# A change to a kernel

A Trainium2 kernel in Tile. Each change is traced through the code before it is run; then its result is given, and at the end why.

## The inputs

From the reference program:

~~~python
kernel_name = 'mk_decoder_postln_d4_seqx_r8_d1dc69'
~~~

The reference program's inputs, by name, type and shape:

~~~text
x: float32 [8, 128, 128]
ctx_1024: float32 [8, 128, 128]
mask_Bx1xSxS2_bk1: bool [8, 1, 128, 128]
L0_attn_Wk: float32 [128, 128]
L0_attn_Wv: float32 [128, 128]
L0_attn_Wr: float32 [128, 128]
L0_attn_time_decay: float32 [128]
L0_attn_time_first: float32 [128]
L0_xattn_gamma_media: float32 [128]
L0_xattn_beta_media: float32 [128]
L0_xattn_gamma_lat: float32 [128]
L0_xattn_beta_lat: float32 [128]
L0_xattn_Wq: float32 [128, 1024]
L0_xattn_bq: float32 [1024]
L0_xattn_Wkv: float32 [128, 2048]
L0_xattn_bkv: float32 [2048]
L0_xattn_Wo: float32 [1024, 128]
L0_xattn_bo: float32 [128]
L0_ffn_router_w: float32 [8, 128]
L0_ffn_w13: float32 [8, 128, 512]
L0_ffn_w2: float32 [8, 256, 128]
L1_attn_rot_w: float32 [3, 128]
L1_attn_scale: float32 [1]
L1_attn_bias: float32 []
L1_xattn_Wq: float32 [128, 128]
L1_xattn_bq: float32 [128]
L1_xattn_Wk: float32 [128, 128]
L1_xattn_bk: float32 [128]
L1_xattn_Wv: float32 [128, 128]
L1_xattn_bv: float32 [128]
L1_xattn_Wo: float32 [128, 128]
L1_xattn_bo: float32 [128]
L1_ffn_w_gate: float32 [384, 128]
L1_ffn_w_up: float32 [384, 128]
L1_ffn_w_down: float32 [128, 384]
L2_attn_mix_k: float32 [1, 1, 128]
L2_attn_mix_v: float32 [1, 1, 128]
L2_attn_mix_r: float32 [1, 1, 128]
L2_attn_W_key: float32 [128, 128]
L2_attn_W_value: float32 [128, 128]
L2_attn_W_receptance: float32 [128, 128]
L2_attn_W_output: float32 [128, 128]
L2_attn_time_decay: float32 [16]
L2_attn_time_first: float32 [16]
L2_xattn_wq: float32 [128, 128]
L2_xattn_bq: float32 [128]
L2_xattn_wk: float32 [128, 128]
L2_xattn_bk: float32 [128]
L2_xattn_wv: float32 [128, 128]
L2_xattn_bv: float32 [128]
L2_xattn_wo: float32 [128, 128]
L2_xattn_bo: float32 [128]
L2_ffn_ln1_w: float32 [128]
L2_ffn_ln2_w: float32 [128]
L2_ffn_wq: float32 [128, 128]
L2_ffn_wk: float32 [128, 64]
L2_ffn_wv: float32 [128, 64]
L2_ffn_wo: float32 [128, 128]
L2_ffn_router_w: float32 [128, 8]
L2_ffn_w_gate: float32 [8, 128, 448]
L2_ffn_w_up: float32 [8, 128, 448]
L2_ffn_w_down: float32 [8, 448, 128]
L3_attn_A_log: float32 [64]
L3_attn_WB: float32 [64, 128]
L3_attn_WC: float32 [128, 64]
L3_attn_D: float32 [128]
L3_attn_Wg: float32 [64, 128]
L3_attn_bg: float32 [64]
L3_attn_Wout: float32 [128, 128]
L3_attn_bout: float32 [128]
L3_attn_gamma: float32 [128]
L3_attn_beta: float32 [128]
L3_ffn_router_w: float32 [160, 128]
L3_ffn_expert_bias: float32 [160]
L3_ffn_w_gate: float32 [160, 64, 128]
L3_ffn_w_down: float32 [160, 128, 64]
L3_ffn_w_gate_shared: float32 [64, 128]
L3_ffn_w_down_shared: float32 [128, 64]
~~~

## The kernel

This version passes the check below. Parts that the changes do not touch are left out, as marked.

~~~python
from contextlib import ExitStack, nullcontext
import numpy as np
import concourse.bass as bass
import concourse.tile as tile
from concourse import bass_isa, mybir
from concourse._compat import with_exitstack
F32 = mybir.dt.float32
BF16 = mybir.dt.bfloat16
U8 = mybir.dt.uint8
U32 = mybir.dt.uint32
I32 = mybir.dt.int32
AF = mybir.ActivationFunctionType
ALU = mybir.AluOpType
AX = mybir.AxisListType
PSUM = bass.MemoryType.PSUM
DRAM = bass.MemoryType.DRAM
P = 128
B = 8
T = 128
D = 128
NT = B * T
NH = 16
HD = 8
FMAX = float(np.finfo(np.float32).max)
FMIN = float(np.finfo(np.float32).tiny)
ROUND = 12582912.0
MASKED = -3.0e38
SCALE0 = float(np.float32(P ** -0.5))
RSQRT8 = float(np.float32(1.0) / np.sqrt(np.float32(8.0)))
CONST = {}
# ... lines 31 to 37 stand in the diff
    ("causal", 128),
    ("cos", 128),
    ("sin", 128),
    ("tri", 64),
    ("tidx", 128),
    ("ones", 128),
    ("below", 80),
    ("index", 1),
):
    CONST[_name] = (_at, _at + _n)
    _at += _n
# ... lines 49 to 51 left out
for _name, _n in (
# ... lines 53 to 57 left out
    ("bq0", 8),
    ("bk0", 8),
    ("bv0", 8),
    ("rot_c", 3),
    ("rot_s", 3),
    ("scale1", 1),
    ("bias1", 1),
    ("bq1", 1),
    ("bk1", 1),
    ("bq2", 1),
    ("bk2", 1),
# ... lines 69 to 76 stand in the diff
    ("beta3", 1),
    ("a_log", 1),
    ("bg", 1),
):
    VEC[_name] = (_at, _at + _n)
    _at += _n
NVEC = _at
ROW = {}
_at = 0
for _name, _n in (
    ("bo0", 128),
# ... lines 88 to 93 left out
    ("bv2", 128),
    ("bo2", 128),
# ... lines 96 to 102 left out
SQUARE = [
    "L0k", "L0r", "L0v",
    "x1q", "x1k", "x1v", "x1o",
    "a2k", "a2v", "a2r", "a2o",
# ... lines 107 to 133 left out
UP_BY = ((mybir.EngineType.Pool, 0, 6), (mybir.EngineType.DVE, 6, 8))
DOWN_BY = (
    (mybir.EngineType.SP, 0, 3), (mybir.EngineType.Activation, 3, 6),
    (mybir.EngineType.Pool, 6, 7), (mybir.EngineType.DVE, 7, 8),
# ... lines 138 to 141 left out
def tile_decoder(
# ... lines 143 to 151 left out
    rows: bass.AP,
# ... lines 153 to 162 left out
):
# ... lines 164 to 166 left out
    work = ctx.enter_context(tc.tile_pool(name="work", bufs=3))
    small = ctx.enter_context(tc.tile_pool(name="small", bufs=6))
    before_l3 = ctx.enter_context(ExitStack())
    stream = before_l3.enter_context(tc.tile_pool(name="stream", bufs=5))
    mid = before_l3.enter_context(tc.tile_pool(name="mid", bufs=1))
    third = before_l3.enter_context(tc.tile_pool(name="third", bufs=1))
    ps_tr = ctx.enter_context(tc.tile_pool(name="ps_tr", bufs=2, space=PSUM))
    ps_out = ctx.enter_context(tc.tile_pool(name="ps_out", bufs=2, space=PSUM))
    banks = ctx.enter_context(ExitStack())
    def two_pools():
        nonlocal ps_mm, ps_sc
        ps_mm = banks.enter_context(tc.tile_pool(name="ps_mm", bufs=2, space=PSUM))
        ps_sc = banks.enter_context(tc.tile_pool(name="ps_sc", bufs=2, space=PSUM))
    ps_mm = ps_sc = None
    two_pools()
    dram = ctx.enter_context(tc.tile_pool(name="dram", bufs=1, space=DRAM))
    xT0 = state.tile([P, NT], F32, tag="xT", name="xT_in")
# ... lines 184 to 213 left out
    def cst(name):
        a, b = CONST[name]
        return const_sb[:, a:b]
    def vec(name, n=P, at=0, cols=1):
        a = VEC[name][0] + at
        return vec_sb[:n, a : a + cols]
# ... lines 220 to 222 left out
    def sq(name):
        return sq_sb[:, SQUARE.index(name), :]
# ... lines 225 to 245 left out
    def tile_of(pool, tag, shape=None, bufs=None):
        return pool.tile(shape or [P, NT], F32, tag=tag, name=tag, bufs=bufs)
    turn = [0]
    def copy(dst, src):
        turn[0] += 1
        if turn[0] % 2:
            nc.vector.tensor_copy(dst, src)
        else:
            nc.scalar.copy(dst, src)
    def mm(dst, lhsT, rhs, start=True, stop=True):
        nc.tensor.matmul(dst, lhsT, rhs, start=start, stop=stop)
    def half(ap, i):
        return ap[:, i * 512 : (i + 1) * 512]
    def tok(ap, b):
        return ap[:, b * T : (b + 1) * T]
    def spread(ap, n):
        return ap.unsqueeze(2).to_broadcast([ap.shape[0], ap.shape[1], n])
    def repeat(ap, n):
        return ap.unsqueeze(1).to_broadcast([ap.shape[0], n, ap.shape[1]])
    def project(lhsT, rhs, evac, m=P):
        for i in range(2):
            ps = ps_mm.tile([P, 512], F32, tag="mm", name="ps_proj")
            mm(ps[:m], lhsT, half(rhs, i))
            evac(i, ps[:m])
    def to_T(src, evac):
        ps = ps_tr.tile([P, 4, P], F32, tag="tr", name="ps_T")
# ... lines 272 to 280 left out
    def normed(dst, src):
        mv = small.tile([P, 4, 2], F32, tag="ln_mv", name="ln_mv")
        for i in range(4):
            st = small.tile([P, 6], F32, tag="ln_st", name="ln_st")
# ... lines 285 to 302 left out
    def biased(x, name, biases=None):
        xb = work.tile([P, B, D], F32, tag="xb", name="xb", bufs=1)
        nc.gpsimd.tensor_tensor(xb, x, repeat(row(name) if biases is None else biases, B), ALU.add)
        return xb
    class Finish:
        def __init__(self, resid, last=False, turned=True, of=None):
            self.resid, self.last, self.stats = resid, last, {}
            of = of or state
            self.x = of.tile([P, B, D], F32, tag="x", name="x_nat")
            self.xT = of.tile([P, NT], F32, tag="xT", name="x_T") if turned and not last else None
        def norm(self, i, delta, scale=None):
            part = slice(4 * i, 4 * i + 4)
            h = delta
            if self.resid is not None:
                h = work.tile([P, 4, D], F32, tag="fin_h", name="fin_h", bufs=2)
                if scale is None:
                    nc.vector.tensor_tensor(h, delta, self.resid[:, part, :], ALU.add)
                elif scale.shape[1] == 1:
                    nc.vector.scalar_tensor_tensor(h, delta, scale, self.resid[:, part, :], ALU.mult, ALU.add)
                else:
                    for j in range(4):
                        nc.vector.scalar_tensor_tensor(
                            h[:, j, :], delta[:, j, :], scale[:, j : j + 1], self.resid[:, 4 * i + j, :],
                            ALU.mult, ALU.add,
                        )
            self.stats[i] = normed(self.x[:, part, :], h)
            if self.last:
                nc.sync.dma_start(out=out[:, part, :], in_=self.x[:, part, :])
        def turn(self, i):
            if not self.last:
                to_T(
                    self.x[:, 4 * i : 4 * i + 4, :],
                    lambda ps: nc.scalar.copy(half(self.xT, i), ps.rearrange("p a b -> p (a b)")),
                )
    def finish(resid, delta, last=False):
        f = Finish(resid, last)
        for i in range(2):
            f.norm(i, delta(i))
            f.turn(i)
        return f.x, f.xT
    def mm_out(lhsT, rhs, i, n=P):
        ps = ps_out.tile([P, 4, D], F32, tag="out", name="ps_o")
        for j in range(4):
            mm(ps[:, j, :], tok(lhsT, 4 * i + j)[:n], rhs)
        return ps
    def softmax8(lg):
        n = lg.shape[1]
        def few(tag, shape):
            return small.tile(shape, F32, tag=f"{tag}{n}", name=tag, bufs=2)
# ... lines 352 to 364 left out
    def top2(xt, rw, eps, bs=range(B)):
        n = len(bs)
        def few(tag, shape, bufs=2):
            return small.tile(shape, F32, tag=f"{tag}{n}", name=tag, bufs=bufs)
# ... lines 369 to 372 left out
        shape = [P, n, 8, 8]
        other = pr.unsqueeze(2).to_broadcast(shape)
        own = pr.unsqueeze(3).to_broadcast(shape)
# ... lines 376 to 403 left out
    def attention16(pool, qT, kT, values, heads, hm, mask_of, done, between=None):
# ... lines 405 to 407 left out
        ps, pT, avs, o, sh = {}, {}, {}, {}, {}
        def scores(b):
# ... lines 410 to 416 left out
            for g in range(4):
                rows = slice(32 * g, 32 * g + 32)
# ... lines 419 to 502 left out
    quantT = mid.tile([P, 9, P], F32, name="quantT")
    def quantized_weights(pool):
        blocks = quant_sb.rearrange("p a (c k) -> p (a c) k", k=32)
        am = pool.tile([P, 36], F32, name="wq_am")
        nc.vector.tensor_reduce(am, blocks, AX.X, ALU.max, apply_absolute_value=True)
# ... lines 508 to 522 left out
    class FirstAttention:
        def __init__(self, pool, x, xT):
            self.xT = xT
            self.f = Finish(x, turned=False)
            w = tile_of(pool, "l0_w", [P, 1])
            nc.scalar.activation(w, vec("decay0"), AF.Exp)
            self.nw = tile_of(pool, "l0_nw", [P, 1])
            nc.vector.tensor_scalar_mul(self.nw, w, -1.0)
            self.r, self.s = tile_of(pool, "l0_r"), tile_of(pool, "l0_s")
        def inner(self, i):
            pr = ps_mm.tile([P, 512], F32, tag="mm", name="ps_proj")
            mm(pr, sq("L0r"), half(self.xT, i))
            nc.scalar.activation(half(self.r, i), pr, AF.Sigmoid)
            pk = ps_sc.tile([P, 512], F32, tag="sc", name="ps_k")
# ... lines 537 to 542 left out
        def outer(self, i):
            self.f.norm(i, mm_out(self.s, sq("L0v"), i))
# ... lines 545 to 555 left out
                ps = ps_mm.tile([P, 4, P], F32, tag="mm", name="ps_w")
# ... lines 557 to 565 left out
            ps = ps_sc.tile([P, 3, 8], F32, tag="sc", name="ps_b")
# ... lines 567 to 572 left out
            ps = ps_mm.tile([P, D], F32, tag="mm", name="ps_r")
# ... lines 574 to 587 left out
    class Rows:
        def __init__(self, src, i, stats=None):
            self.src, self.i, self.given = src, i, stats
            self.n = work.tile([P, 4, D], F32, tag="x0_n", name="x0_n", bufs=2)
            self.mv = small.tile([P, 4, 2], F32, tag="ln_mv", name="ln_mv")
        def stats(self, j):
            st = small.tile([P, 6], F32, tag="ln_st", name="ln_st")
# ... lines 595 to 618 left out
    class ContextAttention:
        def __init__(self, pool, x):
            self.pool = pool
            self.qs, self.pTs, self.oTs, self.sc, self.outs = {}, {}, {}, {}, {}
            self.xb = work.tile([P, B, D], F32, tag="xb", name="xb", bufs=1)
            self.x = x
            self.f = Finish(self.xb)
            self.cq = tile_of(pool, "x0_c", [P, B, 8], bufs=1)
        def biased(self, i):
            part = slice(4 * i, 4 * i + 4)
            nc.gpsimd.tensor_tensor(self.xb[:, part, :], self.x[:, part, :], repeat(row0, 4), ALU.add)
# ... lines 630 to 634 left out
        def queries(self, b):
            q = tile_of(self.pool, "x0_q", [P, 8, T])
            for g in range(2):
                ps = ps_mm.tile([P, 4, T], F32, tag="mm", name="ps_q")
                for j in range(4):
                    mm(ps[:, j, :], qk0[:, 4 * g + j, :], kvT[:, b, 1, :])
                four = slice(4 * g, 4 * g + 4)
                nc.vector.tensor_tensor(q[:, four, :], ps, spread(bias0[:, 0, four], T), ALU.add)
            self.qs[b] = q
        def scores(self, u):
            b, hp = divmod(u, 4)
            ps = ps_sc.tile([P, 2, 256], F32, tag="sc", name="ps_s")
# ... lines 647 to 682 left out
            po = ps_mm.tile([P, 4, T], F32, tag="mm", name="ps_oT")
# ... lines 684 to 714 left out
    class FirstExperts:
        def __init__(self, pool, x, xT):
            self.pool, self.xT, self.hT = pool, xT, {}
            self.f = Finish(x, of=third)
            self.acc = tile_of(pool, "e_acc", [P, B, D], bufs=1)
            nc.gpsimd.memset(self.acc, 0.0)
            self.w, self.loaded = {}, {}
# ... lines 722 to 733 left out
                pg = ps_mm.tile([P, 512], F32, tag="mm", name="ps_g")
                mm(pg, t[:, c * P : (c + 1) * P], half(self.xT, i))
                pu = ps_sc.tile([P, 512], F32, tag="sc", name="ps_u")
# ... lines 737 to 754 left out
        def norm(self, i):
            self.f.norm(i, self.acc[:, 4 * i : 4 * i + 4, :])
# ... lines 757 to 788 left out
            pg = ps_mm.tile([P, 512], F32, tag="mm", name="ps_g")
            mm(pg, gate, half(xt, i))
            pu = ps_sc.tile([P, 512], F32, tag="sc", name="ps_u")
# ... lines 792 to 803 left out
        with tc.manual_schedule(engines={mybir.EngineType.PE}):
# ... lines 805 to 824 left out
    class RotatedAttention:
        def __init__(self, pool, x, xT):
# ... lines 827 to 852 left out
        def project(self, i):
            for n, dst, engine in ((0, self.q, nc.scalar.copy), (1, self.k, nc.vector.tensor_copy)):
                ps = ps_out.tile([P, 512], F32, tag="out", name="ps_proj")
                mm(ps, self.rot[:, n, :], half(self.xT, i))
                dst[i] = tile_of(self.pool, f"l1_{n}", [P, 512], bufs=1)
                engine(dst[i], ps)
        def values(self, i):
            self.v[i] = tile_of(self.pool, "l1_v", [P, 4, D], bufs=1)
            nc.scalar.copy(self.v[i], mm_out(self.xT, self.rot[:, 2, :], i))
# ... lines 862 to 880 left out
        def outputs(self, i):
# ... lines 882 to 891 left out
            den, rd = (small.tile([P, 4], F32, tag="l1_" + t, name="l1_" + t) for t in ("den", "rd"))
# ... lines 893 to 896 left out
    class ContextAttention16:
        def __init__(self, pool, x, xT, pre, bq, bk, bv, bo, mask_of):
            self.pool, self.x, self.xT, self.pre, self.mask_of = pool, x, xT, pre, mask_of
            self.bq, self.bk, self.bv, self.bo = bq, bk, bv, bo
            self.qT, self.kT = tile_of(pool, "xa_q", bufs=1), tile_of(pool, "xa_k", bufs=1)
            self.xb = work.tile([P, B, D], F32, tag="xb", name="xb", bufs=1)
            self.f = Finish(self.xb)
        def biased(self, i):
            part = slice(4 * i, 4 * i + 4)
            nc.gpsimd.tensor_tensor(self.xb[:, part, :], self.x[:, part, :], repeat(row(self.bo), 4), ALU.add)
        def keys(self, i):
            ps = ps_out.tile([P, 512], F32, tag="out", name="ps_proj")
            mm(ps, sq(self.pre + "k"), half(ctxT_sb, i))
            nc.scalar.activation(half(self.kT, i), ps, AF.Identity, bias=vec(self.bk))
        def queries(self, i):
            ps = ps_out.tile([P, 512], F32, tag="out", name="ps_proj")
            mm(ps, sq(self.pre + "q"), half(self.xT, i))
            nc.vector.tensor_scalar(half(self.qT, i), ps, vec(self.bq), RSQRT8, ALU.add, ALU.mult)
        def values(self, i):
            ps = mm_out(ctxT_sb, sq(self.pre + "v"), i)
            bvs = row(self.bv).rearrange("p (h d) -> p h d", d=HD)
            for j in range(4):
                nc.vector.tensor_tensor(
                    vaug[j][:, :, 0:HD], ps[:, j, :].rearrange("p (h d) -> p h d", d=HD), bvs, ALU.add
                )
        def done(self, i, oT, step):
            if step == 0:
                self.f.norm(i, mm_out(oT, sq(self.pre + "o"), i))
            else:
                self.f.turn(i)
        def run(self, between=None):
            attention16(
                self.pool, self.qT, self.kT, self.values, lambda h: h, "hm4", self.mask_of, self.done, between
            )
    def first_layers(x, xT):
        with ExitStack() as open_:
            def pool_of(name, bufs, side=None):
                return open_.enter_context(tc.tile_pool(name=name, bufs=bufs, side=side))
            with tc.manual_schedule(engines={mybir.EngineType.PE}):
                with tc.tile_pool(name="l0a", bufs=1) as pool:
# ... lines 937 to 952 left out
                extra = {
# ... lines 954 to 964 left out
                    12: (lambda: fold("row"), lambda: x0.biased(0), lambda: x0.biased(1)),
                    20: (lambda: x0.f.turn(0),),
                }
                for u in range(4 * B + 3):
# ... lines 969 to 973 left out
                    for step in extra.get(u, ()):
                        step()
# ... lines 976 to 981 left out
                for k in range(4, 2 * E0 + 1):
# ... lines 983 to 985 left out
                    if k == 5:
                        x0.f.turn(1)
                    elif k == 6:
# ... lines 989 to 991 left out
                        with tc.tile_pool(name="wq", bufs=1) as pool:
# ... lines 993 to 995 left out
                    elif k == 8:
                        moe.norm(0)
                    elif k == 9:
                        moe.f.turn(0)
                    elif k == 10:
                        a1.project(0)
                        a1.values(0)
                    elif k == 11:
                        a1.scores(0)
                        x1 = ContextAttention16(
# ... lines 1006 to 1008 left out
                    elif k == 12:
                        a1.turned(0)
                        x1.keys(0)
                    elif k == 13:
                        a1.outputs(0)
                    elif k == 15:
                        a1.f.turn(0)
                        x1.biased(0)
                moe.norm(1)
                x1.queries(0)
                def between(b, at):
                    if b > 3:
                        return
                    for step in {
                        (0, 1): (lambda: x1.keys(1),),
                        (0, 2): (lambda: moe.f.turn(1), lambda: a1.project(1)),
                        (1, 0): (lambda: a1.values(1),),
                        (1, 1): (lambda: a1.scores(1),),
                        (2, 0): (lambda: a1.turned(1),),
                        (2, 1): (lambda: a1.outputs(1),),
                        (3, 1): (lambda: a1.f.turn(1), lambda: x1.queries(1), lambda: x1.biased(1)),
                    }.get((b, at), ()):
# ... lines 1031 to 1046 stand in the diff
        with tc.tile_pool(name="l1f", bufs=1) as pool:
            def one(tag):
                return tile_of(pool, tag, [P, 1])
            def wide(tag):
                return tile_of(pool, tag, [P, 3 * NT])
            def third(t, c):
                return t[:, c * NT : (c + 1) * NT]
            def sixth(t, k):
                return half(third(t, k // 2), k % 2)
            def largest(dst, src):
                nc.vector.tensor_reduce(dst, src, AX.X, ALU.max, apply_absolute_value=True)
            def over_all(tag, am):
                m, al = one(tag + "_m"), one(tag + "_al")
                nc.vector.tensor_reduce(m, am, AX.X, ALU.max)
                nc.gpsimd.partition_all_reduce(al, m, P, bass_isa.ReduceOp.max)
                return al
            def step_of(tag, al, unit):
                s, r = one(tag + "_s"), one(tag + "_r")
                if unit is None:
                    nc.vector.tensor_scalar(s, al, 1.0 / qmax, 1e-12, ALU.mult, ALU.max)
                    nc.vector.reciprocal(r, s)
                else:
                    nc.vector.tensor_scalar(s, al, per_q[unit], 1e-12, ALU.mult, ALU.max)
                    nc.vector.reciprocal(r, s)
                    nc.vector.tensor_tensor(r, r, units[unit], ALU.mult)
                return s, r
            units, per_q = {}, {}
            def unit(name, a, b):
                units[name], per_q[name] = one(name + "_u"), one(name + "_uq")
                nc.vector.tensor_tensor(units[name], a, b, ALU.mult)
                nc.vector.tensor_scalar_mul(per_q[name], units[name], 1.0 / qmax)
            def rounded(engine, dst, src, r):
                if engine is act:
                    nc.scalar.activation(dst, src, AF.Identity, bias=round_sb, scale=r)
                else:
                    nc.vector.tensor_scalar(dst, src, r, ROUND, ALU.mult, ALU.add)
# ... lines 1083 to 1086 left out
            xq, up, gate, sig = tile_of(pool, "qx"), wide("q_up"), wide("q_gate"), wide("q_sig")
            am = {n: tile_of(pool, n + "_am", [P, k]) for n, k in (("x", 2), ("g", 6), ("u", 6), ("p", 3), ("o", 3))}
            tiny = one("q_tiny")
            def project6(w0, n, dst, k):
                c, i = k % 3, k // 3
                ps = (ps_mm, ps_sc)[k % 2].tile([P, 512], F32, tag=("mm", "sc")[k % 2], name="ps_proj")
                mm(ps, quantT[:, w0 + c, :], half(xq, i))
                nc.scalar.copy(half(third(dst, c), i), ps)
                largest(am[n][:, k : k + 1], ps)
            def sigmoid(c):
                nc.scalar.activation(third(sig, c), third(gate, c), AF.Sigmoid, scale=s_g)
            def gated(c):
                t = third(sig, c)
                nc.vector.tensor_scalar(t, t, 65536.0, 65535.0, ALU.mult, ALU.min)
                nc.vector.tensor_scalar(t, t, 0.0, ROUND, ALU.max, ALU.add)
                times(t, t, third(gate, c))
                largest(am["p"][:, c : c + 1], t)
# ... lines 1104 to 1110 stand in the diff
                units["x"], per_q["x"] = s_x, one("x_uq")
                nc.vector.tensor_scalar_mul(per_q["x"], s_x, 1.0 / qmax)
                for k in range(6):
                    project6(0, "g", gate, k)
                    if k == 0:
                        nc.scalar.activation(tiny, s_x, AF.Sigmoid)
                al_g = over_all("g", am["g"])
                project6(3, "u", up, 0)
                project6(3, "u", up, 1)
                s_g, r_g = step_of("g", al_g, "x")
                for c in range(3):
                    rounded(dve, third(gate, c), third(gate, c), r_g)
                    whole(third(gate, c))
# ... lines 1124 to 1129 left out
                al_u = over_all("u", am["u"])
                gated(1)
                s_u, r_u = step_of("u", al_u, "x")
                unit("p", s_g, small_sb)
                for c in range(3):
                    rounded(act, third(up, c), third(up, c), r_u)
                    nc.scalar.activation(third(up, c), third(up, c), AF.Identity, bias=unround_sb)
                gated(2)
                al_p = over_all("p", am["p"])
                s_p, r_p = step_of("p", al_p, "p")
                unit("o", s_p, s_u)
                for c in range(3):
                    t = third(sig, c)
                    rounded(act if c else dve, t, t, r_p)
                    times(t, t, third(up, c))
                    largest(am["o"][:, c : c + 1], t)
                al_o = over_all("o", am["o"])
                nc.scalar.activation(tiny, eps5, AF.Sqrt)
                s_o, r_o = step_of("o", al_o, "o")
                for i in range(2):
                    t = sig.rearrange("p (c t) -> p c t", c=3)[:, :, 512 * i : 512 * i + 512]
# ... lines 1151 to 1233 stand in the diff
            def rms_T(pool, src, w, tag):
                dst = tile_of(pool, tag)
                for i in range(2):
                    n = tile_of(pool, "rms_n", [P, 4, D], bufs=2)
                    rms_normed(n, src[:, 4 * i : 4 * i + 4, :])
                    to_T(
                        n,
                        lambda ps: nc.scalar.activation(
                            half(dst, i), ps.rearrange("p a b -> p (a b)"), AF.Copy, scale=vec(w)
                        ),
                    )
                return dst
            with tc.tile_pool(name="l2at", bufs=1) as pool:
                hT = rms_T(pool, x, "ln1", "l2_hT")
                def turned(a, b, tag):
# ... lines 1249 to 1251 left out
                    project(
                        sq(b),
                        hT,
                        lambda i, ps: nc.vector.tensor_tensor(
                            view(half(sw, i)), view(ps), repeat(cst("sin"), 4), ALU.mult
                        ),
                    )
                    def rest(i, ps):
                        nc.vector.tensor_tensor(view(half(dst, i)), view(ps), repeat(cst("cos"), 4), ALU.mult)
                        nc.gpsimd.tensor_tensor(half(dst, i), half(dst, i), half(sw, i), ALU.add)
                    project(sq(a), hT, rest)
                    return dst
                qT, kT = turned("f2q", "f2qs", "l2_q"), turned("f2k", "f2ks", "l2_k")
                def values(i):
                    pv = ps_out.tile([P, 4, 64], F32, tag="out", name="ps_v")
                    for j in range(4):
                        mm(pv[:, j, :], tok(hT, 4 * i + j), msc("wv2"))
                    for j in range(4):
                        copy(vaug[j][:, 0:8, 0:HD], pv[:, j, :].rearrange("p (h d) -> p h d", d=HD))
                def done(i, oT, step):
                    if step == 0:
                        part = slice(4 * i, 4 * i + 4)
                        nc.vector.tensor_tensor(x2[:, part, :], mm_out(oT, sq("f2o"), i), x[:, part, :], ALU.add)
                attention16(pool, qT, kT, values, lambda h: h // 2, "hm4s", lambda b: causal_bf, done)
            with tc.tile_pool(name="l2m", bufs=2) as pool:
                hT = rms_T(keep, x2, "ln2", "l2_h2")
                xx = tile_of(pool, "l2_xx", [P, B, D], bufs=1)
                nc.gpsimd.tensor_tensor(xx, x, x2, ALU.add)
                return finish(xx, packed8(pool, hT, msc("rw2"), 0.0, w_moe2, M2, "w2_d"))
    def l3_attn(x, xT):
        S = 64
        xb = biased(x, "bout")
        with tc.tile_pool(name="l3a", bufs=1) as pool:
            a = tile_of(pool, "l3_A", [S, 1])
            nc.scalar.activation(a, vec("a_log", S), AF.Exp)
            g, u, st = (tile_of(pool, t, [S, NT]) for t in ("l3_g", "l3_u", "l3_st"))
            project(
                msc("wg3"),
                xT,
                lambda i, ps: nc.scalar.activation(half(g, i), ps, AF.Sigmoid, bias=vec("bg", S)),
                S,
            )
            project(
                msc("wb3"),
                xT,
                lambda i, ps: nc.vector.tensor_tensor(half(u, i), half(g, i), ps, ALU.mult),
                S,
            )
            for b in range(B):
                nc.vector.tensor_tensor_scan(
                    tok(st, b), a.to_broadcast([S, T]), tok(u, b), 0.0, ALU.mult, ALU.add
                )
            dx = tile_of(pool, "l3_dx", [P, B, D])
            nc.gpsimd.tensor_tensor(dx, x, repeat(row("d3"), B), ALU.mult)
# ... lines 1306 to 1324 left out
    def l3_xattn(x, xT):
        with tc.tile_pool(name="l3x", bufs=2) as pool:
            def delta(i):
                ps = ps_mm.tile([P, 4, T], F32, tag="mm", name="ps_h")
# ... lines 1329 to 1337 left out
    def l3_ffn(x, xT):
        pe, pool_, dve = mybir.EngineType.PE, mybir.EngineType.Pool, mybir.EngineType.DVE
        act, sp = mybir.EngineType.Activation, mybir.EngineType.SP
        with tc.tile_pool(name="l3f", bufs=2) as pool:
# ... lines 1342 to 1349 left out
            used = ps_mm.tile([H3, 2, B], F32, tag="mm", name="ps_used")
            hs = []
            def logits(bs):
                ps = ps_sc.tile([P, len(bs), E3], F32, tag="sc", name="ps_lg")
# ... lines 1354 to 1383 left out
                ps = ps_mm.tile([P, 512], F32, tag="mm", name="ps_proj")
# ... lines 1385 to 1395 left out
                ranks = ps_sc.tile([P, 2, 2, B], F32, tag="sc", name="ps_rank")
# ... lines 1397 to 1434 left out
            def round_of_items(k, shared):
# ... lines 1436 to 1445 left out
                lists = ps_sc.tile([1, pairs, 2], F32, tag="sc", name="ps_list")
# ... lines 1447 to 1455 left out
                    ps = ps_sc.tile([P, pairs, 2], F32, tag="sc", name="ps_comb")
# ... lines 1457 to 1466 left out
                def fetched(o):
# ... lines 1468 to 1479 left out
                    def put(e, dst, src):
                        if e is sp:
                            nc.sync.dma_start(out=dst, in_=src)
                        elif e is act:
                            nc.scalar.copy(dst, src)
                        elif e is dve:
                            nc.vector.tensor_copy(dst, src)
                        else:
                            nc.gpsimd.tensor_copy(dst, src)
                    for e, c, v in up_by:
                        put(e, wg[:, c : c + 1, :], w3[:, bass.ds(v, 1), 0, I3 * (c % 2) : I3 * (c % 2 + 1)])
                    for e, c, v in down_by:
                        rows_ = slice(I3 * (c % 2), I3 * (c % 2 + 1))
                        put(e, wd[rows_, c // 2 : c // 2 + 1, :], w3[rows_, bass.ds(v, 1), 1, :])
                    xis[o], wgs[o], wds[o] = xi, wg, wd
                def up(o):
                    ps = ps_mm.tile([P, 8, I3], F32, tag="mm", name="ps_g")
                    mm(ps, xis.pop(o), wgs.pop(o))
                    g = work.tile([P, 8, I3], F32, tag="fin_h", name="l3_g", bufs=2)
                    nc.scalar.activation(g, ps, AF.Silu)
                    gs[o] = g
                def weighted(o):
                    g = gs[o]
                    nc.vector.tensor_tensor(g, g, spread(comb[:, 8 * o : 8 * o + 8], I3), ALU.mult)
                def turned(o):
                    h = work.tile([P, 4, T], F32, tag="x0_n", name="l3_h", bufs=2)
                    to_T(gs.pop(o).rearrange("p (a j) i -> p a (j i)", j=2), lambda t: nc.scalar.copy(h, t))
                    hTs[o] = h
                def down(o):
                    po = ps_out.tile([P, D], F32, tag="out", name="ps_acc")
# ... lines 1510 to 1514 left out
                def step(o):
                    if 0 < o < N3:
                        up(o)
                    if o < N3:
                        weighted(o)
                    if o > 1:
                        down(o - 2)
                    if o + 2 < N3:
                        fetched(o + 2)
                    if 0 < o <= N3:
                        turned(o - 1)
# ... lines 1526 to 1534 left out
                for o in range(N3 - 2):
                    step(o)
                with tc.block() if shared else nullcontext():
                    if shared:
                        tc.mark_branch_hint_location("further", "LikelyTaken", engines=[dve, act, pe])
                    for o in range(N3 - 2, N3 + 2):
                        step(o)
            with tc.manual_schedule(engines={pe, pool_, dve, act, sp}):
# ... lines 1543 to 1547 left out
            with tc.If(total > N3, preferred_fallthrough_block=True, label="further"):
                with tc.manual_schedule(engines={pe, pool_, dve, act, sp}):
                    for k in range(1, -(-B * (H3 // 4) // N3)):
                        round_of_items(k, False)
            f = Finish(None, last=True)
            for i in range(2):
                f.norm(i, acc[:, 4 * i : 4 * i + 4, :])
            return f.x, f.xT
    def load_w3():
        pool = ctx.enter_context(tc.tile_pool(name="l3w", bufs=1))
        w = pool.tile([P, H3, 2, P], F32, name="w3")
        for c in range(0, H3, CH3):
            nc.sync.dma_start(out=w[:, c : c + CH3], in_=w_moe3[:, c : c + CH3])
# ... lines 1561 to 1567 stand in the diff
            w3 = load_w3()
def _constants():
    c = np.zeros((P, NCONST), np.float32)
    def put(name, a):
        lo, hi = CONST[name]
# ... lines 1573 to 1579 stand in the diff
    own = i[:, None] % 32 // HD == np.arange(4)[None, :]
    put("hm4", own)
    put("hm4s", own * RSQRT8)
    put("causal", np.where(i[None, :] <= i[:, None], 0.0, MASKED))
    inv = np.float32(1.0) / np.float32(10000.0) ** (np.arange(0, HD, 2, dtype=np.float32) / np.float32(HD))
    ang = (np.arange(T, dtype=np.float32)[:, None] * inv[None, :]).astype(np.float32)
    own = ang.T[i % 4]
    put("cos", np.cos(own))
    put("sin", np.where((i % HD < 4)[:, None], -np.sin(own), np.sin(own)))
    e = np.arange(8)
    put("tri", (e[None, :] < e[:, None]).reshape(1, 64))
    put("tidx", np.arange(T)[None, :])
    put("ones", 1.0)
    put("below", i[:, None] < np.arange(H3)[None, :])
    put("index", i[:, None])
    return c
def _packed(z):
    f = {}
    nat = lambda a: np.ascontiguousarray(a.transpose(1, 0, 2))
    chan = lambda a: np.ascontiguousarray(a.transpose(2, 0, 1).reshape(D, NT))
# ... lines 1600 to 1602 left out
    f["mask"] = np.ascontiguousarray(m.reshape(B, T, T).transpose(1, 0, 2))
    f["consts"] = _constants()
    v = np.zeros((P, NVEC), np.float32)
    def put(name, a):
        a = np.asarray(a)
        lo, hi = VEC[name]
        v[: a.shape[0], lo:hi] = a.reshape(a.shape[0], -1)
    rot = z["L1_attn_rot_w"].reshape(3, 64, 2)
    put("decay0", z["L0_attn_time_decay"])
    for n, k in (
        ("g_media", "L0_xattn_gamma_media"), ("b_media", "L0_xattn_beta_media"),
        ("g_lat", "L0_xattn_gamma_lat"), ("b_lat", "L0_xattn_beta_lat"),
        ("bq1", "L1_xattn_bq"), ("bk1", "L1_xattn_bk"), ("bq2", "L2_xattn_bq"), ("bk2", "L2_xattn_bk"),
        ("ln1", "L2_ffn_ln1_w"), ("ln2", "L2_ffn_ln2_w"),
        ("gamma3", "L3_attn_gamma"), ("beta3", "L3_attn_beta"), ("a_log", "L3_attn_A_log"), ("bg", "L3_attn_bg"),
    ):
        put(n, z[k])
    put("bq0", z["L0_xattn_bq"].reshape(8, P).T)
    put("bk0", z["L0_xattn_bkv"][:1024].reshape(8, P).T)
    put("bv0", z["L0_xattn_bkv"][1024:].reshape(8, P).T)
    put("rot_c", np.repeat(rot[:, :, 0], 2, axis=1).T)
    put("rot_s", np.repeat(rot[:, :, 1], 2, axis=1).T)
    put("scale1", np.broadcast_to(z["L1_attn_scale"].reshape(1), (P,)))
# ... lines 1626 to 1633 stand in the diff
            z["L0_xattn_bo"],
            z["L0_xattn_gamma_media"], z["L0_xattn_beta_media"], z["L0_xattn_gamma_lat"], z["L0_xattn_beta_lat"],
            z["L1_xattn_bv"], z["L1_xattn_bo"], z["L2_xattn_bv"], z["L2_xattn_bo"],
            z["L3_attn_bout"], z["L3_attn_D"], z["L3_ffn_expert_bias"],
        ]
    )
    c = np.arange(P)
    swap = c // HD * HD + (c % HD + 4) % HD
    rep = c // (2 * HD) * HD + c % HD
    repswap = c // (2 * HD) * HD + (c % HD + 4) % HD
    f["squares"] = np.ascontiguousarray(
        np.stack(
# ... lines 1646 to 1654 left out
            axis=1,
        )
    )
    g = np.zeros((P, NMISC), np.float32)
# ... lines 1659 to 1662 left out
    ):
        lo, hi = MISC[n]
        g[: a.shape[0], lo:hi] = a
    f["misc"] = g
    f["w_q0"] = np.ascontiguousarray(z["L0_xattn_Wq"].reshape(D, 8, P).transpose(2, 1, 0))
    f["w_kv0"] = np.ascontiguousarray(z["L0_xattn_Wkv"].reshape(D, 16, P).transpose(2, 1, 0))
    f["w_o0"] = np.ascontiguousarray(z["L0_xattn_Wo"].reshape(8, P, D).transpose(1, 0, 2))
    f["w_moe0"] = np.ascontiguousarray(
        np.concatenate(
            [
                z["L0_ffn_w13"].transpose(1, 0, 2),
                z["L0_ffn_w2"].reshape(E0, 2, P, D).transpose(2, 0, 1, 3).reshape(P, E0, 2 * D),
            ],
            axis=2,
        )
    )
    f["w_quant"] = np.ascontiguousarray(
        np.concatenate(
            [
                z["L1_ffn_w_gate"].reshape(3, P, D).transpose(1, 0, 2),
                z["L1_ffn_w_up"].reshape(3, P, D).transpose(1, 0, 2),
                z["L1_ffn_w_down"].reshape(D, 3, P),
            ],
            axis=1,
        )
    )
    def chunks(gate, up, down):
        parts = [a.transpose(1, 0, 2).reshape(D, -1, P) for a in (gate, up)]
        parts.append(down.reshape(-1, P, D).transpose(1, 0, 2))
        return np.ascontiguousarray(np.stack(parts, axis=2))
    f["w_moe2"] = chunks(z["L2_ffn_w_gate"], z["L2_ffn_w_up"], z["L2_ffn_w_down"])
    wg = z["L3_ffn_w_gate"].reshape(E3 * I3, D).T.reshape(D, H3, P)
    wd = z["L3_ffn_w_down"].transpose(0, 2, 1).reshape(H3, P, D).transpose(1, 0, 2)
    f["w_moe3"] = np.ascontiguousarray(np.stack([wg, wd], axis=2))
    return f
def kernel(**inputs):
# ... lines 1699 to 1703 left out
    for name, a in packed.items():
        a = np.ascontiguousarray(a)
        arrays[f"in_{name}_dram"] = a
        args.append(nc.dram_tensor(f"in_{name}_dram", a.shape, mybir.dt.from_np(a.dtype), kind="ExternalInput").ap())
# ... lines 1708 to 1712 left out
~~~

## The check

Each version is built for the chip and then run in the instruction-level simulator with its race detector on. The run must end, and the outputs must be finite and agree with the reference within bounds. A version can fail by a data race, a semaphore race, a deadlock, NaN or inf, wrong values, a read of memory that it has not written, or a refusal by the build. The simulator fills memory that was never written with NaN and refuses most reads of bytes that still belong to an earlier tile. Tile gives a tile its slot at its first write; tiles of one tag take their slots in the order in which the code first writes them, while other ready work may be reordered; a deadlock over slots is found when the kernel is built. The race detector takes semaphore waits and drains, with what follows from them, as order. Queue order serves between TensorE's matmuls and transposes, except in the row-tile case below; on another engine it does not order a compute instruction's write after an earlier compute instruction's read, whatever the distance. It also counts as data races, when nothing orders them, two engines on one PSUM bank and 32-partition quadrant, reads included; two matmuls from different row tiles of one tiling mode into one bank and quadrant; and two Pool instructions in which different Q7 cores both read or both write the same 16 partitions, the cores being counted from each operand's start partition. A wait on an engine's compute instruction covers its earlier compute instructions. Most reads of SBUF or PSUM bytes last written under another tensor's name are refused, padding included.

## Change 1, to the kernel above

~~~diff
--- before.py
+++ after.py
@@ -31,7 +31,8 @@
 _at = 0
 for _name, _n in (
     ("ident", 128),
-    ("bones", 128),
+    ("bones", 32),
+    ("heads", 128),
     ("jsign", 128),
     ("hm4", 4),
     ("hm4s", 4),
@@ -69,8 +70,8 @@
     ("mix_k", 1),
     ("mix_v", 1),
     ("mix_r", 1),
-    ("decay2", 1),
-    ("first2", 1),
+    ("decay2", 2),
+    ("first2", 2),
     ("ln1", 1),
     ("ln2", 1),
     ("gamma3", 1),
@@ -1031,16 +1032,7 @@
                         step()
                 x1.run(between)
             return x1.f.x, x1.f.xT
-    def l2_xattn(x, xT):
-        with tc.tile_pool(name="xax2", bufs=2) as pool:
-            a = ContextAttention16(pool, x, xT, "x2", "bq2", "bk2", "bv2", "bo2", lambda b: None)
-            for i in range(2):
-                a.biased(i)
-                a.keys(i)
-                a.queries(i)
-            a.run()
-            return a.f.x, a.f.xT
-    def l1_ffn(x, xT):
+    def l1_ffn(x, xT, decay):
         qmax = 32767.0
         pe, pool_ = mybir.EngineType.PE, mybir.EngineType.Pool
         dve, act = mybir.EngineType.DVE, mybir.EngineType.Activation
@@ -1104,7 +1096,11 @@
             with tc.manual_schedule(engines={pe, pool_, dve, act}):
                 for i in range(2):
                     largest(am["x"][:, i : i + 1], half(xT, i))
-                s_x, r_x = step_of("x", over_all("x", am["x"]), None)
+                decay.exponents()
+                al_x = over_all("x", am["x"])
+                decay.powers()
+                decay.weights()
+                s_x, r_x = step_of("x", al_x, None)
                 for i in range(2):
                     rounded(dve, half(xq, i), half(xT, i), r_x)
                     whole(half(xq, i))
@@ -1151,83 +1147,138 @@
                     rounded(act if i else dve, t, t, r_o)
                     whole(t)
             f = Finish(x)
-            for i in range(2):
-                ps = ps_out.tile([P, 4, D], F32, tag="out", name="ps_o")
-                for j in range(4):
-                    for c in range(3):
-                        mm(ps[:, j, :], tok(half(third(sig, c), i), j), quantT[:, 6 + c, :], c == 0, c == 2)
-                f.norm(i, ps, s_o)
-                f.turn(i)
-            return f.x, f.xT
-    def l2_attn(x, xT):
-        with tc.tile_pool(name="l2a", bufs=1) as pool:
-            def tl(tag):
-                return tile_of(pool, tag)
-            def v3(ap):
-                return ap.rearrange("p (b t) -> p b t", t=T)
-            la, eu, ew = (tile_of(pool, t, [P, 1]) for t in ("l2_la", "l2_eu", "l2_ew"))
-            nc.scalar.activation(la, vec("decay2"), AF.Exp)
+            with tc.manual_schedule(engines={pe}):
+                for i in range(2):
+                    ps = ps_out.tile([P, 4, D], F32, tag="out", name="ps_o")
+                    for j in range(4):
+                        for c in range(3):
+                            mm(ps[:, j, :], tok(half(third(sig, c), i), j), quantT[:, 6 + c, :], c == 0, c == 2)
+                    f.norm(i, ps, s_o)
+                f.turn(0)
+            return f
+    class Decay:
+        def __init__(self, pool):
+            self.la, self.eu, self.ew = (tile_of(pool, t, [P, 2]) for t in ("l2_la", "l2_eu", "l2_ew"))
+            self.apow, self.ranext = (tile_of(pool, t, [P, 2, T]) for t in ("l2_ap", "l2_ra"))
+            self.w = tile_of(pool, "l2_w", [P, 3, 2, P])
+            self.one, self.om = tile_of(pool, "l2_one", [P, 1]), tile_of(pool, "l2_om", [P, 3])
+        def exponents(self):
+            la = self.la
+            nc.scalar.activation(la, vec("decay2", cols=2), AF.Exp)
             nc.vector.tensor_scalar_mul(la, la, -1.0)
-            nc.scalar.activation(ew, la, AF.Exp)
-            nc.scalar.activation(eu, vec("first2"), AF.Exp)
-            apow, anext, ranext = (tile_of(pool, t, [P, T]) for t in ("l2_ap", "l2_an", "l2_ra"))
-            nc.scalar.activation(apow, cst("tidx"), AF.Exp, scale=la)
-            nc.vector.scalar_tensor_tensor(apow, apow, FMIN, apow, ALU.is_ge, ALU.mult)
-            nc.vector.tensor_scalar_mul(anext, apow, ew)
-            nc.vector.scalar_tensor_tensor(anext, anext, FMIN, anext, ALU.is_ge, ALU.mult)
-            nc.vector.reciprocal(ranext, anext)
-            prev = tl("l2_prev")
-            nc.gpsimd.memset(v3(prev)[:, :, 0:1], 0.0)
-            nc.gpsimd.tensor_copy(v3(prev)[:, :, 1:T], v3(xT)[:, :, 0 : T - 1])
-            def mixed(name):
-                om = small.tile([P, 1], F32, tag="l2_om", name="l2_om")
-                nc.vector.tensor_scalar(om, vec(name), -1.0, 1.0, ALU.mult, ALU.add)
-                m = tile_of(pool, "l2_m", bufs=2)
-                nc.scalar.activation(m, prev, AF.Copy, scale=om)
-                nc.vector.scalar_tensor_tensor(m, xT, vec(name), m, ALU.mult, ALU.add)
-                return m
-            ek, ekv, r = tl("l2_ek"), tl("l2_ekv"), tl("l2_r")
-            project(sq("a2k"), mixed("mix_k"), lambda i, ps: nc.scalar.activation(half(ek, i), ps, AF.Exp))
-            project(
-                sq("a2v"),
-                mixed("mix_v"),
-                lambda i, ps: nc.vector.tensor_tensor(half(ekv, i), half(ek, i), ps, ALU.mult),
-            )
-            project(sq("a2r"), mixed("mix_r"), lambda i, ps: nc.scalar.activation(half(r, i), ps, AF.Sigmoid))
-            sk = tl("l2_sk")
-            project(cst("bones"), ek, lambda i, ps: nc.scalar.copy(half(sk, i), ps))
-            def past(src, tag):
-                f, cs, st = tl("l2_f"), tl(tag + "c"), tl(tag + "s")
-                nc.vector.tensor_tensor(v3(f), v3(src), repeat(ranext, B), ALU.mult)
-                nc.gpsimd.memset(v3(cs)[:, :, 0:1], 0.0)
-                for b in range(B):
-                    nc.vector.tensor_tensor_scan(
-                        tok(cs, b)[:, 1:T],
-                        one.to_broadcast([P, T - 1]),
-                        tok(f, b)[:, 0 : T - 1],
-                        0.0,
-                        ALU.mult,
-                        ALU.add,
-                    )
-                nc.vector.tensor_tensor(v3(cs), v3(cs), repeat(apow, B), ALU.mult)
-                ok = pool.tile([P, NT], U32, tag="l2_ok", name="l2_ok")
-                nc.vector.tensor_single_scalar(ok, cs, FMAX, ALU.is_le)
+            nc.scalar.activation(self.ew, la, AF.Exp)
+            nc.scalar.activation(self.eu, vec("first2", cols=2), AF.Exp)
+            for k in range(2):
+                nc.scalar.activation(self.apow[:, k, :], cst("tidx"), AF.Exp, scale=la[:, k : k + 1])
+        def powers(self):
+            ap, an = self.apow, self.ranext
+            nc.vector.memset(self.one, 1.0)
+            nc.vector.scalar_tensor_tensor(ap, ap, FMIN, ap, ALU.is_ge, ALU.mult)
+            for k in range(2):
+                nc.vector.tensor_scalar_mul(an[:, k, :], ap[:, k, :], self.ew[:, k : k + 1])
+            nc.vector.scalar_tensor_tensor(an, an, FMIN, an, ALU.is_ge, ALU.mult)
+            nc.vector.reciprocal(an, an)
+        def weights(self):
+            for n, (w, mix) in enumerate((("a2k", "mix_k"), ("a2v", "mix_v"), ("a2r", "mix_r"))):
+                om = self.om[:, n : n + 1]
+                nc.gpsimd.tensor_scalar(om, vec(mix), -1.0, 1.0, ALU.mult, ALU.add)
+                nc.gpsimd.tensor_scalar_mul(self.w[:, n, 0, :], sq(w), vec(mix))
+                nc.gpsimd.tensor_scalar_mul(self.w[:, n, 1, :], sq(w), om)
+    class DecayAttention:
+        def __init__(self, pool, decay, x, xT):
+            self.pool, self.dec, self.xT = pool, decay, xT
+            self.f = Finish(x)
+            self.ek, self.ekv, self.r, self.rd = {}, {}, {}, {}
+        def tl(self, tag, n=4, dtype=F32, bufs=1):
+            return self.pool.tile([P, n, T], dtype, tag=f"{tag}{n}", name=tag, bufs=bufs)
+        def mixed(self, n, i):
+            ps = (ps_mm, ps_sc)[n % 2].tile([P, 4, T], F32, tag=("mm", "sc")[n % 2], name="ps_mix")
+            x = half(self.xT, i).rearrange("p (b t) -> p b t", t=T)
+            mm(ps, self.dec.w[:, n, 0, :], x, True, False)
+            mm(ps[:, :, 1:T], self.dec.w[:, n, 1, :], x[:, :, 0 : T - 1], False, True)
+            return ps
+        def keys(self, i):
+            self.ek[i] = self.tl("l2_ek", bufs=2)
+            nc.scalar.activation(self.ek[i], self.mixed(0, i), AF.Exp)
+        def values(self, i):
+            self.ekv[i] = self.tl("l2_ekv", bufs=2)
+            nc.vector.tensor_tensor(self.ekv[i], self.ek[i], self.mixed(1, i), ALU.mult)
+        def gates(self, i):
+            self.r[i] = self.tl("l2_r", bufs=2)
+            nc.scalar.activation(self.r[i], self.mixed(2, i), AF.Sigmoid)
+        def past(self, src, k):
+            n = src.shape[1]
+            f, cs, st = self.tl("l2_f", n), self.tl("l2_c", n), self.tl("l2_s", n, bufs=2)
+            ok = self.tl("l2_ok", n, U32)
+            nc.gpsimd.memset(cs[:, :, 0:1], 0.0)
+            nc.gpsimd.memset(st, 0.0)
+            nc.vector.tensor_tensor(f, src, repeat(self.dec.ranext[:, k, :], n), ALU.mult)
+            for b in range(n):
+                nc.vector.tensor_tensor_scan(
+                    cs[:, b, 1:T], self.dec.one.to_broadcast([P, T - 1]), f[:, b, 0 : T - 1],
+                    0.0, ALU.mult, ALU.add,
+                )
+            nc.vector.tensor_tensor(cs, cs, repeat(self.dec.apow[:, k, :], n), ALU.mult)
+            nc.vector.tensor_single_scalar(ok, cs, FMAX, ALU.is_le)
+            if k == 0:
                 nc.vector.tensor_scalar_max(cs, cs, -FMAX)
-                nc.gpsimd.memset(st, 0.0)
-                nc.vector.copy_predicated(st, ok, cs)
-                return st
-            one = tile_of(pool, "l2_one", [P, 1])
-            nc.vector.memset(one, 1.0)
-            den = past(sk, "l2_b")
-            nc.vector.scalar_tensor_tensor(den, sk, eu, den, ALU.mult, ALU.add)
+            nc.vector.copy_predicated(st, ok, cs)
+            nc.vector.scalar_tensor_tensor(st, src, self.dec.eu[:, k : k + 1], st, ALU.mult, ALU.add)
+            return st
+        def denominators(self, i):
+            sk = ps_out.tile([P, 1, T], F32, tag="out", name="ps_sk")
+            for b in range(4):
+                mm(sk[32 * b : 32 * b + 32, 0, :], cst("bones"), self.ek[i][:, b, :])
+            den = self.past(sk, 1)
             nc.vector.tensor_scalar_max(den, den, 1e-6)
-            rden = tl("l2_rd")
-            nc.vector.reciprocal(rden, den)
-            num = past(ekv, "l2_a")
-            nc.vector.scalar_tensor_tensor(num, ekv, eu, num, ALU.mult, ALU.add)
-            nc.gpsimd.tensor_tensor(rden, rden, r, ALU.mult)
-            nc.vector.tensor_tensor(num, num, rden, ALU.mult)
-            return finish(x, lambda i: mm_out(num, sq("a2o"), i))
+            self.rd[i] = self.tl("l2_rd", 1, bufs=2)
+            nc.vector.reciprocal(self.rd[i], den)
+        def numerators(self, i):
+            self.ekv[i] = self.past(self.ekv[i], 0)
+        def quotients(self, i):
+            ps = ps_out.tile([P, 4, T], F32, tag="out", name="ps_rd")
+            for b in range(4):
+                rows = slice(32 * b, 32 * b + 32)
+                mm(ps[:, b, :], cst("heads")[rows], self.rd[i][rows, 0, :])
+            nc.vector.tensor_tensor(self.r[i], self.r[i], ps, ALU.mult)
+            nc.vector.tensor_tensor(self.ekv[i], self.ekv[i], self.r[i], ALU.mult)
+        def outer(self, i):
+            ps = ps_out.tile([P, 4, D], F32, tag="out", name="ps_o")
+            for j in range(4):
+                mm(ps[:, j, :], self.ekv[i][:, j, :], sq("a2o"))
+            self.f.norm(i, ps)
+    def second_attentions(f1, decay):
+        with tc.tile_pool(name="xax2", bufs=2) as xpool, tc.tile_pool(name="l2a", bufs=1) as pool:
+            with tc.manual_schedule(engines={mybir.EngineType.PE}):
+                a = DecayAttention(pool, decay, f1.x, f1.xT)
+                a.keys(0)
+                a.values(0)
+                a.denominators(0)
+                x2 = ContextAttention16(xpool, a.f.x, a.f.xT, "x2", "bq2", "bk2", "bv2", "bo2", lambda b: None)
+                x2.keys(0)
+                x2.keys(1)
+                f1.turn(1)
+                a.keys(1)
+                a.values(1)
+                a.gates(0)
+                a.gates(1)
+                a.numerators(0)
+                a.quotients(0)
+                a.outer(0)
+                a.denominators(1)
+                a.f.turn(0)
+                x2.biased(0)
+                x2.queries(0)
+                def between(b, at):
+                    for step in {
+                        (0, 1): (lambda: a.numerators(1), lambda: a.quotients(1)),
+                        (0, 2): (lambda: a.outer(1),),
+                        (2, 2): (lambda: a.f.turn(1),),
+                        (3, 1): (lambda: x2.queries(1), lambda: x2.biased(1)),
+                    }.get((b, at), ()):
+                        step()
+                x2.run(between)
+            return x2.f.x, x2.f.xT
     def l2_ffn(x, xT):
         with tc.tile_pool(name="l2x", bufs=1) as keep:
             x2 = tile_of(keep, "l2_x2", [P, B, D])
@@ -1561,7 +1612,10 @@
         return w
     w3 = None
     x, xT = first_layers(x0, xT0)
-    for layer in (l1_ffn, l2_attn, l2_xattn, l2_ffn, l3_attn, l3_xattn, l3_ffn):
+    with tc.tile_pool(name="l2p", bufs=1) as pool:
+        decay = Decay(pool)
+        x, xT = second_attentions(l1_ffn(x, xT, decay), decay)
+    for layer in (l2_ffn, l3_attn, l3_xattn, l3_ffn):
         x, xT = layer(x, xT)
         if layer is l2_ffn:
             before_l3.close()
@@ -1573,7 +1627,8 @@
         c[:, lo:hi] = a
     i = np.arange(P)
     put("ident", np.eye(P))
-    put("bones", i[:, None] // HD == i[None, :] // HD)
+    put("bones", i[:, None] // HD == np.arange(32)[None, :])
+    put("heads", i[:, None] % 32 == i[None, :] // HD)
     j = np.zeros((P, P))
     j[i, i ^ 1] = np.where(i % 2 == 0, 1.0, -1.0)
     put("jsign", j)
@@ -1626,8 +1681,10 @@
     put("bias1", np.broadcast_to(z["L1_attn_bias"].reshape(1), (P,)))
     for n in ("mix_k", "mix_v", "mix_r"):
         put(n, z["L2_attn_" + n].reshape(P))
-    put("decay2", np.repeat(z["L2_attn_time_decay"], HD))
-    put("first2", np.repeat(z["L2_attn_time_first"], HD))
+    for n, k in (("decay2", "L2_attn_time_decay"), ("first2", "L2_attn_time_first")):
+        own = np.zeros((4, 32), np.float32)
+        own[:, :NH] = z[k]
+        put(n, np.stack([np.repeat(z[k], HD), own.reshape(P)], axis=1))
     f["vecs"] = v
     f["rows"] = np.concatenate(
         [
~~~

### Trace

1. Hunks in order.
- CONST: `bones` shrinks to 32 columns, `heads` (128) is new; later offsets move by 32.
- VEC: `decay2` and `first2` get 2 columns each.
- `l2_xattn` is removed; `l1_ffn` takes `decay`.
- `decay.exponents/powers/weights` are called inside the manual schedule of `l1_ffn`.
- The tail of `l1_ffn` goes under a PE manual schedule, turns only half 0 and returns `f`.
- `l2_attn` becomes `Decay` (pool `l2p`), `DecayAttention` (pool `l2a`; PSUM tags `mm`, `sc`, `out`) and `second_attentions`.
- The driver opens `l2p` around both calls.
- Host: new `bones`, `heads`, two-column `decay2`/`first2`.

2. Host layout. `bones[p, c] = p//8 == c` is nonzero for c in 0..15; columns 16..31 are zero. `heads[p, c] = p%32 == c//8`. Column 1 of `decay2` holds head h at partition 32b+h and 0 at 32b+16..31. Offsets come from the running `_at`, and `vec("decay2", cols=2)` reads the two columns. Layouts agree.

3. `Decay`. Write order: `la`, `ew`, `eu`, `apow` in `exponents`; `one`, `ranext` in `powers`; `om`, `w` in `weights`. Each is written whole before `DecayAttention` reads it: `w[:, n, 0/1, :]` for n = 0..2, `om` columns 0..2. For padding partitions decay is 0, so la = -1, apow = e^-t, anext at t=127 is e^-128, below FMIN, flushed to 0, so ranext is inf from about t=87. Do infinities spread? There sk = 0, f = 0·inf = NaN, cs NaN; `is_le` against FMAX is false, `st` was memset to 0, so `copy_predicated` keeps 0. Then st = 0·eu + 0, den = 1e-6, rd = 1e6, finite. The mask `ok` closes it for the values that reach `rd`.

4. Pool instructions in `weights`. All operands are [128, n] starting at partition 0 in SBUF, so core k handles partitions 16k..16k+15 in every instruction; `om` is read by the core that wrote it, and Tile adds the read-after-write wait. No different-core overlap arises.

5. `mixed(n, i)`. `ps` is [128, 4, 128] fp32 = 2 KiB, one bank. `mm(ps, w[:, n, 0], x, True, False)` clears and writes all 512 columns. `mm(ps[:, :, 1:T], w[:, n, 1], x[:, :, 0:T-1], False, True)` adds onto 4×127 columns whose bits are set. Column t gets W·mix·x[t] + W·(1-mix)·x[t-1], column 0 only the first term, as the old `prev` with its zero column gave. Scaling weight rows by `mix` equals scaling input channels, both on the partition axis. Both matmuls have K=128, one row tile.

6. `f1.xT` halves. `f.turn(0)` writes half 0 in `l1_ffn`; `a.keys(0)`, `values(0)` read half 0; `f1.turn(1)` precedes `a.keys(1)`. Written before read. Tags `x`/`xT` of `state`: `f1`, `a.f`, `x2.f` get slots at first write. `a.f.xT` is first written at `a.f.turn(0)`, after the last read of `f1.xT` (`gates(1)`). `a.f.x` is first written in `outer(0)` while `f1.x` is needed until `outer(1)`, so two slots; `x2.f.x` is first written in `done(0, …, 0)`, needing `f1.x` released, which `outer(1)` at (0,2) allows. The `bufs` of `state` and the body of `attention16` are left out.

7. `denominators(i)`. `sk` is [128, 1, 128] in one `out` bank. For b=0..3, `mm(sk[32b:32b+32], bones, ek[:, b, :])` has K=128, M=32: row tile 0, column tiles 0, 32, 64, 96. Each start clears only its own quadrant, and all 128 partitions are written (zeros on padding heads). The Trainium skill, PSUM — Partial Sum Buffer, states that different column tiles may use the same bank on disjoint partitions at once. In `past(sk, 1)`, both `tensor_tensor(f, src, …)` and the final `scalar_tensor_tensor` have one PSUM tensor input, which is legal. `sk` holds an `out` slot until that last DVE read; with 2 slots `x2.keys(0)` takes the other and `x2.keys(1)` waits for whichever is released first, by ScalarE or DVE work needing no later PE instruction. No cycle.

8. SBUF tags in `past`. n=1 uses `l2_f1`, `l2_c1`, `l2_s1`, `l2_ok1`; n=4 uses the `…4` tags. `l2_s4` has 2 slots for two calls. `l2_f4`, `l2_c4`, `l2_ok4` have one slot, freed at the end of `numerators(0)` before `numerators(1)`. `cs[:, :, 0:1]` is memset, 1..127 comes from the scan; `st` is memset whole. `ek4`, `ekv4`, `r4`, `rd1` have two slots for i=0,1. Dropping the `-FMAX` clamp for k=1 is harmless as sk ≥ 0. These all close.

9. `quotients(i)`. `ps = ps_out.tile([P, 4, T])` is 4×128×4 B = 2048 B per partition: exactly one bank. The loop by hand:
- b=0: `heads[0:32]`, `rd[0:32, 0, :]`, K=32, M=128, output `ps[:, 0, :]`, bytes 0..511, partitions 0..127, row tile 0.
- b=1: operands start at partition 32, row tile 32, bytes 512..1023, all four quadrants.
- b=2: row tile 64, bytes 1024..1535.
- b=3: row tile 96, bytes 1536..2047.
The Trainium skill, TensorE: Matmul & The Clock Gate, states that the row position of a matmul is the start partition of its SBUF operands and that such K=32 matmuls run concurrently. So four row tiles of one mode (32×128) write one bank on every quadrant. What orders b=0 against b=1? All four depend only on `rd[i]` and the slot; their bytes are disjoint, so no data dependence links them, and Tile gives two TensorE instructions on one bank queue order only. `manual_schedule` fixes issue order, not completion. No other engine's instruction, wait or drain is written between them. The check excludes queue order across row tiles and counts this pair as a data race; the PSUM page cited in step 7 reports the collision error for it on the chip as well. The suspicion does not close: the race is met at `a.quotients(0)`, b=1, on every schedule.

10. Arithmetic of `quotients`, briefly. out[c, t] = Σp heads[32b+p, c]·rd[32b+p, t] = rd[32b + c//8, t]; padding rows give 0·1e6 = 0. Values would be right. `outer` uses K=128 matmuls into disjoint columns, each with start and stop, no accumulation lost.

11. Build matters. PSUM pools are unchanged at 4×2 banks. New SBUF: `l2p` about 3 KiB for `w` plus 2 KiB for `apow`/`ranext`, live during `l1f`; `l2a` is about 26 KiB beside `xax2`, smaller than the old `l2a` of 4 KiB tiles. The total cannot be formed from the printed lines. Operands at partition 96 are among the listed tile positions 0/32/64/96. `x2.biased(0)` takes the single `xb` slot, whose earlier users lie in `first_layers`. `x2.queries(1)` follows `a.f.turn(1)`, and `biased(1)` follows `outer(1)`.

12. Weighing. The certain fault is step 9: matmuls from row tiles 0, 32, 64, 96 write the single bank of `ps_rd` with no wait between them. Possible earlier faults, a slot deadlock through left-out lines, lack of space next to `l1f`, or a complaint about the masked NaN in `f` for padding partitions, have no printed line that forces them. The forecast is a data race in `quotients(0)`.

Verdict before the run: it fails with a data race (chance of passing: 7 in 100).

### Result

The version produced NaN or inf.

~~~text
NonfiniteError: l2_ra_3048 has 2624 nonfinite elements, 16.015625%
~~~

## Trying a fix

The message counts 2624 nonfinite elements of `l2_ra`, 16.015625% of 16384: one [128, 128] column block, as `past(sk, 1)` reads through `ranext[:, 1, :]`. `own = np.zeros((4, 32), np.float32)` leaves 64 padding partitions at decay 0, so la = -1 and anext = e^-(t+1). It drops below `FMIN` from t = 87 and is flushed; `reciprocal` gives inf in 41 columns, and 64·41 = 2624. Step 3 found these values but took the later mask as cover. A repair must make `ranext` finite itself; padding with the real heads' values does so at the source. Step 9's separate fault would follow: row tiles 0 to 96 write the `ps_rd` bank. A block-diagonal `rd` permits one K=128 matmul, costing less lasting space than wider constants.

~~~diff
--- before.py
+++ after.py
@@ -1232,13 +1232,14 @@
             den = self.past(sk, 1)
             nc.vector.tensor_scalar_max(den, den, 1e-6)
-            self.rd[i] = self.tl("l2_rd", 1, bufs=2)
-            nc.vector.reciprocal(self.rd[i], den)
+            self.rd[i] = self.tl("l2_rd")
+            nc.gpsimd.memset(self.rd[i], 0.0)
+            for b in range(4):
+                rows = slice(32 * b, 32 * b + 32)
+                nc.vector.reciprocal(self.rd[i][rows, b, :], den[rows, 0, :])
         def numerators(self, i):
             self.ekv[i] = self.past(self.ekv[i], 0)
         def quotients(self, i):
             ps = ps_out.tile([P, 4, T], F32, tag="out", name="ps_rd")
-            for b in range(4):
-                rows = slice(32 * b, 32 * b + 32)
-                mm(ps[:, b, :], cst("heads")[rows], self.rd[i][rows, 0, :])
+            mm(ps, cst("heads"), self.rd[i])
             nc.vector.tensor_tensor(self.r[i], self.r[i], ps, ALU.mult)
             nc.vector.tensor_tensor(self.ekv[i], self.ekv[i], self.r[i], ALU.mult)
@@ -1683,6 +1684,5 @@
         put(n, z["L2_attn_" + n].reshape(P))
     for n, k in (("decay2", "L2_attn_time_decay"), ("first2", "L2_attn_time_first")):
-        own = np.zeros((4, 32), np.float32)
-        own[:, :NH] = z[k]
+        own = np.tile(z[k].reshape(NH), (4, 2))
         put(n, np.stack([np.repeat(z[k], HD), own.reshape(P)], axis=1))
     f["vecs"] = v
~~~

All 2624 bad elements lay on padding, so copies of the real heads leave `ranext[:, 1, :]` finite. The zero blocks of `rd` select one quadrant for each block of four, and one row tile writes the bank. `quotients(0)` precedes `denominators(1)`, so one slot suffices; `rd` grows from 1 KiB to 2 KiB per partition. Since the failing version already built, space is a small risk. A race or slot fault in left-out attention lines could still show. Chance of passing: 82 in 100.

The patched version was refused by the build.

~~~text
ValueError: Not enough space for pool "l2a" with 26.5 kb per partition, max_allocated=0 in MemoryType.SB. There was 25.6875 kb per partition left
  Pool allocated at kernel.py:1252
  line 1767, in kernel: tile_decoder(tc, *args)
~~~

### A second try, on top of the first

The run does not test the first cause: the build refused the patch, which fell short on space. `l2a` asked for 26.5 kb per partition and 25.6875 kb were left. Recounted, in KiB: the n = 4 tags `l2_ek`, `l2_ekv`, `l2_r` and `l2_s` take 4 each, `l2_f`, `l2_c` and `l2_ok` 2 each, the n = 1 tags of `past` 2.5, and the wide `l2_rd` 2. The narrow `rd` took 1 in two slots, hence 25.5, which fitted. A repair has to shed at least 0.8125. The block-diagonal operand is needed only in `quotients(i)`, after `numerators(i)` has finished with `f`. So the narrow `rd` returns and the wide tile borrows the tag `l2_f4`; shrinking `l2_s1` to one slot would save only 0.5.

~~~diff
--- before.py
+++ after.py
@@ -1232,14 +1232,16 @@
             den = self.past(sk, 1)
             nc.vector.tensor_scalar_max(den, den, 1e-6)
-            self.rd[i] = self.tl("l2_rd")
-            nc.gpsimd.memset(self.rd[i], 0.0)
-            for b in range(4):
-                rows = slice(32 * b, 32 * b + 32)
-                nc.vector.reciprocal(self.rd[i][rows, b, :], den[rows, 0, :])
+            self.rd[i] = self.tl("l2_rd", 1, bufs=2)
+            nc.vector.reciprocal(self.rd[i], den)
         def numerators(self, i):
             self.ekv[i] = self.past(self.ekv[i], 0)
         def quotients(self, i):
             ps = ps_out.tile([P, 4, T], F32, tag="out", name="ps_rd")
-            mm(ps, cst("heads"), self.rd[i])
+            wide = self.tl("l2_f")
+            nc.gpsimd.memset(wide, 0.0)
+            for b in range(4):
+                rows = slice(32 * b, 32 * b + 32)
+                nc.vector.tensor_copy(wide[rows, b, :], self.rd[i][rows, 0, :])
+            mm(ps, cst("heads"), wide)
             nc.vector.tensor_tensor(self.r[i], self.r[i], ps, ALU.mult)
             nc.vector.tensor_tensor(self.ekv[i], self.ekv[i], self.r[i], ALU.mult)
~~~

The pool returns to 25.5 kb, under 25.6875. Tag `l2_f4` is then used by `numerators(0)`, `quotients(0)`, `numerators(1)`, `quotients(1)` in turn; each use ends without needing a later one, so no slot cycle appears. The memset covers the whole tile before the four quadrant copies. Finite padding and a single row tile close both earlier faults. A race or slot cycle in left-out attention lines remains the main risk, with the simulator's view still unseen past the first message. Chance of passing: 83 in 100.

The patched version passed the check.

The patched version passes, so finite padding and one K=128 matmul together satisfy the check; it was not run on a chip. Neither hunk was tested alone, and the row-tile race never showed. The patch cures the inf at its source. It gives up the four K=32 matmuls, and sharing `l2_f4` makes `numerators(1)` wait for the matmul of `quotients(0)`. The first try's "space is a small risk" was wrong. Another fill for the padding of `decay2` would be a large negative constant, for which `la` is 0 and `ranext` is 1.

## Why change 1 failed

The rule that decides the case is the check's own: the outputs being finite is not enough, since the run stopped on an inf in an intermediate tile, masked later or not. The earlier kernel had the same flush to zero and the same reciprocal, but `np.repeat(z[k], HD)` gave each of the 128 partitions a real head's decay. The message's count leaves no inf for real heads, so their copies in the padding stay finite too.

On a chip, `ok` and `copy_predicated` would likely drop the NaN that follows from the inf; not run.

The second fault, in `quotients`, follows from the rule that queue order does not serve between matmuls from different row tiles of one tiling mode in one bank and quadrant. It was never reached. The patched version has a single row tile there, with the zero blocks of `wide` selecting the quadrant. Before the change no such matmul existed in this layer: `project(cst("bones"), ek, ...)` contracted over all 128 partitions and gave each head's sum at once on its own rows.

The trace in hindsight. Step 3 computed the values correctly ("ranext is inf from about t=87") and then closed them with "The mask `ok` closes it for the values that reach `rd`." It assumed that only values surviving to `rd` are examined. The check lists NaN or inf as a failure of its own.

Step 12 is false where it says that a complaint about the masked NaN has "no printed line that forces" it: the zero fill, the flush and the reciprocal force the inf and the NaN for any input, and the check lists both as failures. It also named `f`, whereas the inf already stands in `ranext`.

The ranking was wrong too. `quotients(0)` reads `rd[0]`, which `denominators(0)` produces from `ranext[:, 1, :]`, so the inf is met first. Step 9's claim that the race "is met at `a.quotients(0)`" agrees with the check's stated rule, but no run shows it. The byte counts of steps 5 and 9 hold, and the first build refusal bears out step 11's "about 26 KiB" for `l2a`: 25.5 before the patches.

To carry over. When a change adds padding partitions to a parameter, run the fill value through every operation that it feeds, here exp, a flush to zero and a reciprocal. Count an inf that a VectorE instruction reads as float32 from a tile as a failure of this check even where a later mask drops it, and rank it by that first read: the message's percentage is of the 16384 elements that `past(sk, 1)` reads, not of the whole tile.
